# A change to a kernel

A Trainium2 kernel in raw Bass. Each change is traced through the code before it is run; then its result is given, and at the end why.

## The inputs

From the reference program:

~~~python
kernel_name = 'mk_conv_attn_hybrid_d2_conv_nchw512_r4_e61d72'
~~~

The reference program's inputs, by name, type and shape:

~~~text
x: float32 [32, 128, 32, 32]
L0_conv_norm_w: float32 [128]
L0_conv_norm_b: float32 [128]
L0_conv_qkv_w: float32 [384, 128]
L0_conv_qkv_b: float32 [384]
L0_conv_proj_w: float32 [128, 128]
L0_conv_proj_b: float32 [128]
L1_attn_wq_s: float32 [128, 128]
L1_attn_wk_s: float32 [128, 128]
L1_attn_wv_r: float32 [128, 32]
L1_attn_wq_r: float32 [128, 128]
L1_attn_wk_ret: float32 [16, 16]
L1_attn_w_out: float32 [128, 128]
L1_ffn_qidx: int32 [128, 128]
L1_ffn_scales: float32 [1024]
L1_ffn_W: float32 [128, 128]
~~~

## The kernel

This version passes the check below. Parts that the changes do not touch are left out, as marked.

~~~python
from contextlib import ExitStack
import numpy as np
import concourse.bass as bass
from concourse import mybir
F32 = mybir.dt.float32
F32R = mybir.dt.float32r
I32 = mybir.dt.int32
ALU = mybir.AluOpType
ACT = mybir.ActivationFunctionType
AXIS = mybir.AxisListType
P = 128
HALF = 512
HEADS = 8
HEAD_DIM = 16
RETRIEVERS = 2
PAIRS = HEADS // 2
GROUP = 4
QUAD = 32
GROUPS_L0 = 8
EPS = 1e-5
EXP_ARG_MAX = 80.0
NF4 = [-1.0, -0.6961928009986877, -0.5250730514526367, -0.39491748809814453, -0.28444138169288635,
       -0.18477343022823334, -0.09105003625154495, 0.0, 0.07958029955625534, 0.16093020141124725,
       0.24611230194568634, 0.33791524171829224, 0.44070982933044434, 0.5626170039176941,
       0.7229568362236023, 1.0]
NF4_BLOCK = 16
VECTOR_LINKS = 36
BANKS = 6
VECTOR_LOAD = {"turn_den": 0.4, "gate_arg": 2.2, "retrieve": 1.6, "out1": 3.5, "ffn": 2, "ln2_stats": 1.5,
               "ln1_stats": 1.5, "ln1_apply": 0.3, "ln2_apply": 0.3, "q0": 2.2, "k0": 2.2, "q1": 2, "k1": 2,
               "x_tokens": 2, "value0": 1.2, "max0": 2, "norm_stats": 2}
LAST_STEP_LOAD = 5
TENSOR_LOAD = {"den": 1.8, "turn_den": 0.9, "turn_u": 0.5, "rqk": 1.7, "mixed_channels": 0.9, "out1": 1.7, "ln2_channels": 0.9,
               "ffn": 1.7, "result": 0.9, "score0": 0.9, "value0": 1.75, "ln1_channels": 0.9, "q1": 1.7, "k1": 1.7,
               "rv": 1.7, "q0": 1.7, "k0": 1.7, "v0": 1.7, "max0": 0.45, "x_tokens": 0.9, "max_rows0": 0.9,
               "max_rows1": 0.45, "values": 0.95}
VALUES_AT = 0.3
SCORES_AT = 0.08
SCORES_SPREAD = 0.18
AHEAD = {"TAIL": -1, "HEAD": 0, "FRONT": 1, "NEXT": 2}
def banks_of(stage):
    return {
        "norm_group_mean": 1, "norm_group_var": 1, "q0": 2, "k0": 2, "v0": 2, "max0": 2, "max_rows0": 2,
        "score0": 1, "x_tokens": 2, "value0": 1, "ln1_channels": 2, "q1": 2, "k1": 2, "rv": 2,
        "scores": 1, "max1": 1, "max_rows1": 1, "rqk": 2, "den": 1, "mixed_channels": 2, "out1": 2,
        "ln2_channels": 2, "ffn": 2, "result": 2,
    }.get(stage, 0)
def schedule():
    steps = [[] for _ in range(32)]
    def put(step, image, stage, arg=0):
        steps[step].append((image, stage, arg))
    for phase in range(4):
        start = 8 * ((phase + 1) % 4)
        image = "HEAD" if phase < 3 else "TAIL"
        put(start + 1, image, "evict_u", phase)
        put(start + 1, image, "den", phase)
        turn = start + (2 if phase == 3 else 3)
        put(turn, image, "turn_den", phase)
        put(turn, image, "turn_u", phase)
        put(turn, image, "gate_arg", phase)
        put(turn + 1, image, "gate", phase)
        put(turn + 1, image, "retrieve", phase)
    put(1, "HEAD", "take_values")
    put(3, "HEAD", "rqk")
    put(4, "TAIL", "mixed_channels")
    put(5, "TAIL", "out1")
    put(5, "TAIL", "ln2_stats")
    for n in range(4):
        put(7 + n // 2, "TAIL", "ln2_apply", n)
        put(18, "FRONT", "ln1_apply", n)
    put(9, "TAIL", "ln2_channels")
    put(10, "TAIL", "ffn")
    put(12, "TAIL", "result")
    for n, step in enumerate((29, 30, 30, 31, 31, 0, 0, 1, 8, 9, 10, 11, 11, 12, 12, 13)):
        put(step, "NEXT" if step > 16 else "FRONT", "score0", n)
    for n, step in enumerate((2, 4, 6, 7, 13, 14, 15, 16)):
        put(step, "FRONT", "value0", n)
    put(16, "FRONT", "ln1_stats")
    put(19, "FRONT", "ln1_channels")
    put(20, "FRONT", "q1")
    put(21, "FRONT", "k1")
    put(23, "FRONT", "rv")
    put(15, "NEXT", "norm_stats")
    put(18, "NEXT", "norm_group_mean")
    put(19, "NEXT", "norm_group_var")
    put(20, "NEXT", "norm_apply")
    put(21, "NEXT", "q0")
    put(22, "NEXT", "k0")
    put(24, "NEXT", "v0")
    for n, step in enumerate((23, 23, 23, 24, 24, 25, 26, 26)):
        put(step, "NEXT", "max0", n)
    put(26, "NEXT", "x_tokens")
    put(28, "NEXT", "max_rows0")
    in_turn = []
    for phase in range(4):
        eight = range(8 * phase, 8 * phase + 8)
        ahead = (phase + 1) % 4
        image = "HEAD" if ahead else "FRONT"
        load = [sum(VECTOR_LOAD.get(stage, 0) for _, stage, _ in steps[step]) for step in eight]
        load[7] += LAST_STEP_LOAD
# ... lines 101 to 105 left out
        for n, step in enumerate(eight):
            maxima = [(image, "max1", (ahead, use)) for use in range(first, first + count[n])]
            first += count[n]
            early = [other for other in steps[step] if other[1] in ("gate", "evict_u", "take_values")]
            placed = [(0.0, one) for one in early]
            total = sum(TENSOR_LOAD.get(stage, 0) for _, stage, _ in steps[step]) or 1
            at = 0.0
            for one in steps[step]:
                if one[1] == "max_rows0":
                    placed.append((0.95, one))
                elif one[1] == "ln1_apply":
                    placed.append((0.1 + 0.22 * one[2], one))
                elif one[1] == "ln2_apply":
                    placed.append(((0.5, 0.65, 0.15, 0.35)[one[2]], one))
                elif one not in early:
                    placed.append((at / total, one))
                    at += TENSOR_LOAD.get(one[1], 0)
            behind = ("HEAD", "values", step - 1) if step else ("TAIL", "values", 31)
            placed.append((VALUES_AT if n else 0.02, behind))
# ... lines 125 to 132 left out
    def __init__(self):
        self.taken = 0
        self.looped = 0
    def take(self):
        bank, before = self.taken % BANKS, self.taken // BANKS + self.looped
        self.taken += 1
        return bank, before
    def skip(self, stage):
        self.taken += banks_of(stage)
class Links:
    def __init__(self, sem):
        self.sem = sem
        self.count = 0
        self.looped = 0
    def next(self):
        self.count += 1
        return self.count + self.looped
def wait(engine, sem, value):
    if not isinstance(value, int) or value > 0:
        engine.wait_ge(sem, value)
def in_order(engine, steps, images, stages, banks=None, links=None, first=None):
    def image_of(b, kinds):
        if first:
            first(b)
        for step in steps:
            for kind, stage, arg in step:
                if kind in kinds:
                    if stage in stages:
                        stages[stage](b + AHEAD[kind], arg)
                    elif banks:
                        banks.skip(stage)
    image_of(-2, ("NEXT",))
    image_of(-1, ("FRONT", "NEXT"))
    image_of(0, ("HEAD", "FRONT", "NEXT"))
    banks_per_image = sum(banks_of(stage) for step in steps for _, stage, _ in step)
    assert banks_per_image % BANKS == 0
    before = links.count if links else 0
    with engine.Fori(1, images - 2) as b:
        if banks:
            banks.looped = (b - 1) * (banks_per_image // BANKS)
        if links:
            links.looped = (b - 1) * VECTOR_LINKS
        image_of(b, tuple(AHEAD))
    if links:
        assert links.count - before == VECTOR_LINKS, links.count - before
        links.looped = (images - 4) * VECTOR_LINKS
    if banks:
        banks.looped = (images - 4) * (banks_per_image // BANKS)
    image_of(images - 2, ("HEAD", "TAIL", "FRONT"))
    image_of(images - 1, ("HEAD", "TAIL"))
    image_of(images, ("TAIL",))
def build(nc, x, norm_w, norm_b, qkv_w, qkv_b, proj_w, proj_b, wq_s, wk_s, wv_r, wq_r, wk_ret, w_out,
          qidx, scales, ffn_w, y):
    images, _, height, width = x.shape
    tokens = height * width
    tiles = tokens // P
    halves = tokens // HALF
    tiles_per_half = HALF // P
    scale0 = float(P) ** -0.5
    scale1 = float(HEAD_DIM) ** -0.5
    ring = 4
    phases = (HEADS // GROUP) * halves
    steps_per_image = phases * tiles
    adds = tiles - 2
    uses_per_phase = GROUP * tiles_per_half * halves
    stack_incs = 16 * 3 * 3 * (PAIRS // 2)
    x_dram = x.rearrange("b c h w -> b c (h w)")
    y_dram = y.rearrange("b c h w -> b c (h w)")
    with ExitStack() as ctx:
        def sb(name, shape, dtype=F32):
            return ctx.enter_context(nc.sbuf_tensor(name, shape, dtype))
        def psum(name, shape):
            return ctx.enter_context(nc.psum_tensor(name, shape, F32))
        def sem(name):
            return ctx.enter_context(nc.semaphore(name))
        ps_u = psum("ps_u", [P, HALF])
        ps_tok = psum("ps_tok", [P, HALF])
        ps_bank = psum("ps_bank", [P, BANKS, HALF])
        ident = sb("ident", [P, P])
        group_mean = sb("group_mean", [P, P])
        ones = sb("ones", [P, P])
        first_row = sb("first_row", [P, P], F32R)
        p0 = sb("p0", [P, tiles, HALF])
        setup_tiles = p0[:, :, :].rearrange("p a (b n) -> p (a b) n", n=P)
        qkv_rows = setup_tiles[:, 0:3, :]
        proj_rows, ffn_rows, wq_r_sb, wk_ret_blocks = (setup_tiles[:, n, :] for n in range(3, 7))
        bias_v, proj_bias, q_value, lora, lora_part = (setup_tiles[:, n, :] for n in range(7, 12))
        q_index = setup_tiles[:, 12, :].bitcast(I32)
# ... lines 221 to 228 left out
        wv_r_sb = sb("wv_r_sb", [P, RETRIEVERS * HEAD_DIM])
        wv_sb = sb("wv_sb", [P, 4, QUAD])
        w_out_sb = sb("w_out_sb", [P, P])
        norm_cols = sb("norm_cols", [P, 2])
# ... lines 233 to 262 left out
        rqk = sb("rqk", [P, tiles, P])
        p1 = sb("p1", [P, ring, GROUP, HALF])
        p_sum = sb("p_sum", [P, GROUP, HALF])
# ... lines 266 to 292 left out
        with nc.Block() as block:
            @block.sync
            def _(sp):
# ... lines 296 to 305 left out
                for to, source in loads:
                    sp.dma_start(to, source).then_inc(weights_loaded, 16)
                with nc.allow_non_contiguous_dma(reason="384 biases, once"):
                    sp.dma_start(qkv_bias[:, :], qkv_b.rearrange("(t o) -> o t", o=P)).then_inc(weights_loaded, 16)
# ... lines 310 to 316 left out
                def link(instruction):
                    instruction.then_inc(links.sem, 1)
                    pool.wait_ge(links.sem, links.next())
# ... lines 320 to 369 left out
                def link(instruction):
                    instruction.then_inc(links.sem, 1)
                    dve.wait_ge(links.sem, links.next())
# ... lines 373 to 399 left out
        def all_images():
# ... lines 401 to 411 left out
            value0_added = sem("value0_added")
            rqk_ready = sem("rqk_ready")
            den_inv_ready = sem("den_inv_ready")
            out1_added = sem("out1_added")
            dve_link = sem("dve_link")
            moments_ready = sem("moments_ready")
            spread_ready = sem("spread_ready")
            var_ready = [sem(f"var{n}_ready") for n in range(3)]
            rstd_ready = [sem(f"rstd{n}_ready") for n in range(3)]
            h_ready = sem("h_ready")
            hi_ready = [sem(f"hi{n}_ready") for n in range(2)]
            lo_ready = [sem(f"lo{n}_ready") for n in range(2)]
            v0_ready = sem("v0_ready")
            p0_ready = sem("p0_ready")
            x_used = sem("x_used")
            shift_ready = [sem(f"shift{n}_ready") for n in range(2)]
            normed_ready = [sem(f"normed{n}_ready") for n in range(2)]
            channels_ready = [sem(f"channels{n}_ready") for n in range(3)]
            rv_next_ready = sem("rv_next_ready")
            rv_ready = sem("rv_ready")
            p1_ready = sem("p1_ready")
            p1_summed = sem("p1_summed")
            values_done = sem("values_done")
            u_evicted = sem("u_evicted")
            p_sum_used = sem("p_sum_used")
            den_evicted = sem("den_evicted")
            gate_arg_ready = sem("gate_arg_ready")
            gate_exp_ready = sem("gate_exp_ready")
            mixed_ready = sem("mixed_ready")
            result_ready = sem("result_ready")
            out_ready = sem("out_ready")
            maxed = [sem(f"maxed{n}") for n in range(2)]
            max_ready = [sem(f"max{n}_ready") for n in range(2)]
            max_row_ready = [sem(f"max_row{n}_ready") for n in range(2)]
            stacked = [sem(f"stacked{n}") for n in range(2)]
            def sync_program(sp):
                def load(b):
                    wait(sp, x_used, halves * b)
                    sp.dma_start(x_sb[:, :], x_dram[bass.ds(b, 1), :, :].rearrange("b c n -> (b c) n"))\
                      .then_inc(x_loaded, 16)
                def stack(b, group):
                    sp.wait_ge(lo_ready[1], 2 * halves * (b + 1))
                    wait(sp, p1_ready, GROUP * (steps_per_image * (b - 1) + (group + 1) * steps_per_image // 2))
                    for pair in range(group * PAIRS // 2, (group + 1) * PAIRS // 2):
                        for part, (q_part, k_part) in enumerate(((q_hi, k_hi), (q_hi, k_lo), (q_lo, k_hi))):
                            sp.dma_start(q_stack[part * QUAD:(part + 1) * QUAD, pair, :].bitcast(F32),
                                         q_part[1][pair * QUAD:(pair + 1) * QUAD, :].bitcast(F32))\
                              .then_inc(stacked[group], 16)
                            for n in range(2):
                                at, row = pair * QUAD + n * HEAD_DIM, part * QUAD + n * HEAD_DIM
                                sp.dma_start(k_stack[row:row + HEAD_DIM, 2 * pair + n, :].bitcast(F32),
                                             k_part[1][at:at + HEAD_DIM, :].bitcast(F32))\
                                  .then_inc(stacked[group], 16)
                def store(b):
                    sp.wait_ge(out_ready, halves * (b + 1))
                    sp.dma_start(y_dram[bass.ds(b, 1), :, :].rearrange("b c n -> (b c) n"), out_sb[:, :])\
                      .then_inc(stored, 16)
                def hold(b):
                    sp.wait_ge(value0_added, tiles * (b + 1))
                    wait(sp, tokens_taken, 16 * b)
                    sp.dma_start(t_held[:, :, :], t_front[:, :, :]).then_inc(tokens_held, 16)
                def take(b):
                    sp.wait_ge(tokens_held, 16 * (b + 1))
                    wait(sp, out_ready, halves * b)
                    sp.dma_start(t_core[:, :, :], t_held[:, :, :]).then_inc(tokens_taken, 16)
                load(0)
# ... lines 478 to 501 left out
                take(images - 1)
                store(images - 1)
                sp.wait_ge(stored, 16 * (images + 1))
            def gpsimd_program(pool):
                def rstd0(b, arg):
                    pool.wait_ge(var_ready[0], b + 1)
                    pool.tensor_tensor(scale_shift0[:, 0:1], group0[:, 3:4], minus_half[:, 0:1], ALU.pow)\
                        .then_inc(rstd_ready[0], 1)
                def rstd_shift(n):
                    def stage(b, arg):
                        pool.wait_ge(var_ready[n + 1], b + 1)
                        pool.tensor_tensor(rstd1[:, n, :], var1[:, n, :], minus_half[:, 0:tiles], ALU.pow)\
                            .then_inc(rstd_ready[n + 1], 1)
                        pool.wait_ge(rstd_ready[n + 1], b + 1)
                        pool.tensor_tensor(shift1[:, n, :], mean1[:, n, :], rstd1[:, n, :], ALU.mult)\
                            .then_inc(shift_ready[n], 1)
                    return stage
                pool.memset(start_mark[:, :], 0.0).then_inc(stored, 16)
                def add_weights(b, step):
                    phase, key_tile = divmod(step, tiles)
                    if not 1 <= key_tile <= adds:
                        return
                    pool.wait_ge(p1_ready, GROUP * (steps_per_image * b + step + 1))
                    if key_tile == 1:
                        wait(pool, p_sum_used, phases * b + phase)
                    else:
                        pool.wait_ge(p1_summed, adds * (phases * b + phase) + key_tile - 1)
                    before = p1[:, (step - 1) % ring, :, :] if key_tile == 1 else p_sum[:, :, :]
                    pool.tensor_tensor(p_sum[:, :, :], before, p1[:, step % ring, :, :], ALU.add)\
                        .then_inc(p1_summed, 1)
                in_order(pool, steps, images, {"values": add_weights, "norm_group_var": rstd0,
                                               "ln1_stats": rstd_shift(0), "ln2_stats": rstd_shift(1)})
            def tensor_program(pe):
                banks = Banks()
                readers = []
                uses_before = []
                def open_bank(reader, value, *awaited):
                    bank, _ = banks.take()
                    if len(readers) >= BANKS and not any(readers[-BANKS][0] is sem for sem in awaited):
                        pe.wait_ge(*readers[-BANKS])
                    readers.append((reader, value))
                    return ps_bank[:, bank, :], bank_filled[bank]
                def first_of_image(b):
                    looped = not isinstance(b, int)
                    if looped or b == 0:
                        uses_before.append(len(readers))
                    if looped or b == images - 2:
                        image_0 = readers[slice(*uses_before)]
                        for reader, value in image_0[-BANKS:]:
                            each = sum(other is reader for other, _ in image_0)
                            readers.append((reader, value + (b - 1) * each))
                def group_mean_of(b, arg):
                    pe.wait_ge(moments_ready, b + 1)
                    out, filled = open_bank(spread_ready, 2 * (b + 1))
                    pe.matmul(out[:, 0:2], group_mean[:, :], moment0[:, :], start=True, stop=True)\
                      .then_inc(filled, 1)
                def group_var_of(b, arg):
                    pe.wait_ge(spread_ready, 2 * (b + 1))
                    out, filled = open_bank(var_ready[0], b + 1)
                    pe.matmul(out[:, 0:1], group_mean[:, :], spread0[:, :], start=True, stop=True)\
                      .then_inc(filled, 1)
                def project(weight, source, ready, count, reader, per_image, order):
                    def stage(b, arg):
                        pe.wait_ge(ready, count * (b + 1))
                        for half in range(halves):
                            out, filled = open_bank(reader, per_image * b + order + half + 1, ready)
                            pe.matmul(out, weight, source[:, half * HALF:(half + 1) * HALF],
                                      start=True, stop=True).then_inc(filled, 1)
                    return stage
                def project_tokens(weight, source, ready, count, reader):
                    def stage(b, arg):
                        pe.wait_ge(ready, count * (b + 1))
                        for half in range(halves):
                            out, filled = open_bank(reader, halves * b + half + 1, ready)
                            for i in range(tiles_per_half):
                                at = half * HALF + i * P
                                last = pe.matmul(out[:, i * P:(i + 1) * P], source[:, at:at + P], weight,
                                                 start=True, stop=True)
                            last.then_inc(filled, 1)
                    return stage
                def project_values(b, arg):
                    pe.wait_ge(channels_ready[0], halves * (b + 1))
                    for half in range(halves):
                        out, filled = open_bank(rv_next_ready, halves * b + half + 1, channels_ready[0])
                        for i in range(tiles_per_half):
                            at = (half * tiles_per_half + i) * P
                            last = pe.matmul(out[:, i * QUAD:i * QUAD + P], channels[:, at:at + P],
                                             wv_sb[:, :, :].rearrange("c a n -> c (a n)"), start=True, stop=True)
                        last.then_inc(filled, 1)
                def turn(source, ready, count, reader):
                    def stage(b, arg):
                        pe.wait_ge(ready, count * (b + 1))
                        for half in range(halves):
                            out, filled = open_bank(reader, halves * b + half + 1, ready)
                            for i in range(tiles_per_half):
                                last = pe.transpose(out[:, i * P:(i + 1) * P],
                                                    source[:, half * tiles_per_half + i, :], ident[:, :])
                            last.then_inc(filled, 1)
                    return stage
                def max0(b, i):
                    if i == 0:
                        pe.wait_ge(lo_ready[0], 2 * halves * (b + 1))
                    for half in range(halves):
                        out, filled = open_bank(maxed[0], halves * (tiles * b + i) + half + 1,
                                                *((lo_ready[0],) if i == 0 else ()))
                        pe.matmul(out, q_hi[0][:, i * P:(i + 1) * P], k_hi[0][:, half * HALF:(half + 1) * HALF],
                                  start=True, stop=True).then_inc(filled, 1)
                def max_rows0(b, arg):
                    pe.wait_ge(max_ready[0], b + 1)
                    for half in range(halves):
                        out, filled = open_bank(max_row_ready[0], halves * b + half + 1)
                        for i in range(tiles_per_half):
                            last = pe.transpose(out[0:QUAD, i * P:(i + 1) * P],
                                                max_cols0[:, half * tiles_per_half + i, :], ident[:, :])
                        last.then_inc(filled, 1)
                def score0(b, n):
                    half, key_tile = divmod(n, tiles)
                    if n == 0:
                        pe.wait_ge(max_row_ready[0], halves * (b + 1))
                    out, filled = open_bank(p0_ready, halves * tiles * b + n + 1, *((max_row_ready[0],) if n == 0 else ()))
                    keys, queries = slice(key_tile * P, (key_tile + 1) * P), slice(half * HALF, (half + 1) * HALF)
                    pe.matmul(out, k_hi[0][:, keys], q_hi[0][:, queries], start=True, stop=False)
                    pe.matmul(out, k_hi[0][:, keys], q_lo[0][:, queries], start=False, stop=False)
                    pe.matmul(out, first_row[:, :], max_row0[:, queries], start=False, stop=False)
                    pe.matmul(out, k_lo[0][:, keys], q_hi[0][:, queries], start=False, stop=True).then_inc(filled, 1)
                def value0(b, query_tile):
                    awaited = ()
                    if query_tile % tiles_per_half == 0:
# ... lines 630 to 632 left out
                        awaited = (v0_ready, p0_ready)
                    out, filled = open_bank(value0_added, tiles * b + query_tile + 1, *awaited)
                    at = query_tile % tiles_per_half * P
                    for key_tile in range(tiles):
                        last = pe.matmul(out[:, 0:P + 1], p0[:, key_tile, at:at + P], v0[:, key_tile, :],
                                         start=(key_tile == 0), stop=(key_tile == tiles - 1))
                    last.then_inc(filled, 1)
                def max1(b, arg):
                    phase, use = arg
                    group, q_half = divmod(phase, halves)
                    if use == 0:
                        pe.wait_ge(stacked[group], stack_incs * (b + 1))
                    i, n, half = use // (GROUP * halves), use // halves % GROUP, use % halves
                    head, at = group * GROUP + n, (q_half * tiles_per_half + i) * P
                    out, filled = open_bank(maxed[1], uses_per_phase * (phases * b + phase) + use + 1)
                    pe.matmul(out, q_stack[0:3 * QUAD, head // 2, at:at + P],
                              k_stack[0:3 * QUAD, head, half * HALF:(half + 1) * HALF],
                              start=True, stop=True).then_inc(filled, 1)
                def max_rows1(b, phase):
                    pe.wait_ge(max_ready[1], phases * b + phase + 1)
                    out, filled = open_bank(max_row_ready[1], phases * b + phase + 1)
                    for i in range(tiles_per_half):
                        last = pe.transpose(out[0:QUAD, i * P:(i + 1) * P], max_cols1[:, i, :], ident[:, :])
                    last.then_inc(filled, 1)
                def scores(b, arg):
                    step, n = arg
                    phase, key_tile = divmod(step, tiles)
                    group, half = divmod(phase, halves)
                    queries, keys = slice(half * HALF, (half + 1) * HALF), slice(key_tile * P, (key_tile + 1) * P)
                    awaited = ()
                    if key_tile == 0 and n == 0:
                        pe.wait_ge(max_row_ready[1], phases * b + phase + 1)
                        awaited = (max_row_ready[1],)
                    out, filled = open_bank(p1_ready, GROUP * (steps_per_image * b + step) + n + 1, *awaited)
                    head = GROUP * group + n
                    pe.matmul(out, k_stack[:, head, keys], q_stack[:, head // 2, queries], start=True, stop=True)\
                      .then_inc(filled, 1)
                def sum_values(b, step):
                    phase, key_tile = divmod(step, tiles)
                    if step == 0:
                        pe.wait_ge(rv_ready, b + 1)
                    if key_tile == 0:
                        wait(pe, u_evicted, phases * b + phase)
                    pe.wait_ge(p1_ready, GROUP * (steps_per_image * b + step + 1))
                    for n in range(GROUP):
                        last = pe.matmul(ps_u[n * QUAD:(n + 1) * QUAD, :], rv[:, key_tile, :],
                                         p1[:, step % ring, n, :], start=(key_tile == 0),
                                         stop=(key_tile == tiles - 1))
                    last.then_inc(values_done, 1)
                def den(b, phase):
                    pe.wait_ge(p1_summed, adds * (phases * b + phase + 1))
                    out, filled = open_bank(den_evicted, phases * b + phase + 1)
                    last_weights = p1[:, (phase * tiles + tiles - 1) % ring, :, :]
                    for source in (p_sum, last_weights):
                        for n in range(GROUP):
                            last = pe.matmul(out[n * QUAD:(n + 1) * QUAD, :], ones[:, 0:QUAD], source[:, n, :],
                                             start=(source is p_sum), stop=(source is last_weights))
                        last.then_inc(p_sum_used if source is p_sum else filled, 1)
                def turn_den(b, phase):
                    pe.wait_ge(den_evicted, phases * b + phase + 1)
                    wait(pe, mixed_ready, phases * b + phase)
                    for i in range(tiles_per_half):
                        last = pe.transpose(ps_tok[:, i * P:(i + 1) * P], den_sb[:, i * P:(i + 1) * P], ident[:, :])
                    last.then_inc(turned_den, 1)
                def turn_u(b, phase):
                    pe.wait_ge(u_evicted, phases * b + phase + 1)
                    pe.wait_ge(den_inv_ready, phases * b + phase + 1)
                    for i in range(tiles_per_half):
                        last = pe.transpose(ps_tok[:, i * P:(i + 1) * P], u_sb[:, i * P:(i + 1) * P], ident[:, :])
                    last.then_inc(turned_u, 1)
                stages = {
                    "norm_group_mean": group_mean_of, "norm_group_var": group_var_of,
                    "q0": project(qk_w[:, 0, :], work, h_ready, 1, lo_ready[0], 2 * halves, 0),
                    "k0": project(qk_w[:, 1, :], work, h_ready, 1, lo_ready[0], 2 * halves, halves),
                    "v0": project_tokens(value_w[:, :], work, h_ready, 1, v0_ready),
                    "max0": max0, "max_rows0": max_rows0, "score0": score0,
                    "x_tokens": turn(x_sb[:, :].rearrange("c (i n) -> c i n", n=P), x_loaded, 16, x_used),
                    "value0": value0,
                    "ln1_channels": turn(work_tok, normed_ready[0], 4, channels_ready[0]),
                    "q1": project(wq_sb[:, :], channels, channels_ready[0], halves, lo_ready[1], 2 * halves, 0),
                    "k1": project(wk_sb[:, :], channels, channels_ready[0], halves, lo_ready[1], 2 * halves, halves),
                    "rv": project_values,
                    "max1": max1, "max_rows1": max_rows1,
                    "rqk": project_tokens(gate_w[:, :], channels, channels_ready[0], halves, rqk_ready),
                    "scores": scores, "values": sum_values, "den": den, "turn_den": turn_den, "turn_u": turn_u,
                    "mixed_channels": turn(mixed, mixed_ready, phases, channels_ready[1]),
                    "out1": project_tokens(w_out_sb[:, :], channels, channels_ready[1], halves, out1_added),
                    "ln2_channels": turn(work_tok, normed_ready[1], 4, channels_ready[2]),
                    "ffn": project_tokens(ffn_w_sb[:, :], channels, channels_ready[2], halves, result_ready),
                    "result": turn(t_core, result_ready, halves, out_ready),
                }
                in_order(pe, steps, images, stages, banks, first=first_of_image)
            def scalar_program(act):
                banks = Banks()
                def read_bank():
                    bank, before = banks.take()
                    act.wait_ge(bank_filled[bank], before + 1)
                    return ps_bank[:, bank, :]
                def halves_to(of_half, ready):
                    def stage(b, arg):
                        for half in range(halves):
                            bank = read_bank()
                            to, columns = of_half(half)
                            act.copy(to, columns(bank)).then_inc(ready, 1)
                    return stage
                def norm_group_mean(b, arg):
                    bank = read_bank()
                    act.activation(spread0[:, :], bank[:, 0:1], ACT.Square, scale=float(2 * halves), bias=minus_sum0[:, :])\
                       .then_inc(spread_ready, 1)
                    act.copy(group0[:, 0:1], bank[:, 0:1]).then_inc(group_read, 1)
                    act.activation(group0[:, 1:2], bank[:, 1:2], ACT.Identity, bias=eps_col[:, :])\
                       .then_inc(spread_ready, 1)
                def norm_group_var(b, arg):
                    bank = read_bank()
                    act.wait_ge(spread_ready, 2 * (b + 1))
                    act.activation(group0[:, 3:4], bank[:, 0:1], ACT.Identity, scale=1.0 / (2 * halves) ** 2,
                                   bias=group0[:, 1:2])\
                       .then_inc(var_ready[0], 1)
# ... lines 751 to 764 left out
                def upper_part(to, layer):
                    def stage(b, arg):
                        if layer:
                            for group in range(2):
                                wait(act, stacked[group], stack_incs * b)
                        for half in range(halves):
                            bank = read_bank()
                            at = slice(half * HALF, (half + 1) * HALF)
                            bias = 0.0 if layer else qkv_bias[:, (0 if to is q_hi[0] else 1):(1 if to is q_hi[0] else 2)]
                            act.activation(to[:, at], bank, ACT.Identity, bias=bias)\
                               .then_inc(hi_ready[layer], 1)
                    return stage
                def v0_part(half):
                    return (v0[:, half * tiles_per_half:(half + 1) * tiles_per_half, 0:P],
                            lambda bank: bank.rearrange("p (i c) -> p i c", c=P))
                def channels_part(half):
                    return channels[:, half * HALF:(half + 1) * HALF], lambda bank: bank
                def rv_values(b, arg):
                    for half in range(halves):
                        columns = read_bank()[:, 0:tiles_per_half * QUAD].rearrange("p (i n) -> p i n", n=QUAD)
                        act.copy(rv_next[:, half * tiles_per_half:(half + 1) * tiles_per_half, :], columns)\
                           .then_inc(rv_next_ready, 1)
                def score0(b, n):
                    if n % tiles == 0:
                        wait(act, value0_added, tiles_per_half * (halves * b + n // tiles))
                    act.activation(p0[:, n % tiles, :], read_bank(), ACT.Exp, scale=scale0).then_inc(p0_ready, 1)
                def max_rows0(b, arg):
                    for half in range(halves):
                        act.copy(max_row0[0:QUAD, half * HALF:(half + 1) * HALF], read_bank()[0:QUAD, :])\
                           .then_inc(max_row_ready[0], 1)
                def max_rows1(b, phase):
                    group, half = divmod(phase, halves)
                    pairs = slice(group * GROUP // 2, (group + 1) * GROUP // 2)
                    act.copy(q_stack[3 * QUAD:, pairs, half * HALF:(half + 1) * HALF],
                             read_bank()[0:QUAD, :].unsqueeze(1).broadcast_to([QUAD, GROUP // 2, HALF]))\
                       .then_inc(max_row_ready[1], 1)
                def rqk_part(half):
                    return (rqk[:, half * tiles_per_half:(half + 1) * tiles_per_half, :],
                            lambda bank: bank.rearrange("p (i c) -> p i c", c=P))
                def normalise(n, source):
                    def stage(b, part):
                        if part == 0:
                            act.wait_ge(shift_ready[n], b + 1)
                        for i in range(part * tiles // 4, (part + 1) * tiles // 4):
                            last = act.activation(work_tok[:, i, :], source[:, i, :], ACT.Identity,
                                                  scale=rstd1[:, n, i:i + 1], bias=shift1[:, n, i:i + 1])
                        last.then_inc(normed_ready[n], 1)
                    return stage
                def take_values(b, arg):
                    act.wait_ge(rv_next_ready, halves * (b + 1))
                    wait(act, values_done, steps_per_image * b)
                    act.copy(rv[:, :, :], rv_next[:, :, :]).then_inc(rv_ready, 1)
                def weights(b, arg):
                    step, n = arg
                    done = steps_per_image * b + step
                    if n == 0:
                        wait(act, values_done, done - ring + 1)
                        phase, key_tile = divmod(step - ring, tiles)
                        if key_tile <= adds:
                            wait(act, p1_summed, adds * (phases * b + phase) + max(key_tile, 1))
                        else:
                            wait(act, den_evicted, phases * b + phase + 1)
                    act.activation(p1[:, step % ring, n, :], read_bank(), ACT.Exp, scale=scale1)\
                       .then_inc(p1_ready, 1)
                def evict_u(b, phase):
                    act.wait_ge(values_done, tiles * (phases * b + phase + 1))
                    act.copy(u_sb[:, :], ps_u[:, :]).then_inc(u_evicted, 1)
                def den(b, phase):
                    act.copy(den_sb[:, :], read_bank()).then_inc(den_evicted, 1)
                def gate(b, phase):
                    act.wait_ge(gate_arg_ready, phases * b + phase + 1)
                    act.activation(gate_exp[:, :, 0], gate_top[:, :], ACT.Exp, scale=-scale1)\
                       .then_inc(gate_exp_ready, 1)
                def result(b, arg):
                    act.wait_ge(stored, 16 * (b + 1))
                    for half in range(halves):
                        bank = read_bank()
                        act.copy(out_sb[:, half * HALF:(half + 1) * HALF], bank)\
                           .then_inc(out_ready, 1)
                stages = {
                    "norm_group_mean": norm_group_mean, "norm_group_var": norm_group_var, "norm_apply": norm_apply,
                    "q0": upper_part(q_hi[0], 0), "k0": upper_part(k_hi[0], 0),
                    "v0": halves_to(v0_part, v0_ready), "score0": score0,
                    "ln1_channels": halves_to(channels_part, channels_ready[0]),
                    "q1": upper_part(q_hi[1], 1), "k1": upper_part(k_hi[1], 1),
                    "rv": rv_values,
                    "max_rows0": max_rows0, "max_rows1": max_rows1, "take_values": take_values,
                    "ln1_apply": normalise(0, t_front), "ln2_apply": normalise(1, t_core),
                    "rqk": halves_to(rqk_part, rqk_ready), "den": den,
                    "scores": weights, "evict_u": evict_u, "gate": gate,
                    "mixed_channels": halves_to(channels_part, channels_ready[1]),
                    "ln2_channels": halves_to(channels_part, channels_ready[2]), "result": result,
                }
                in_order(act, steps, images, stages, banks)
            def vector_program(dve):
                banks, links = Banks(), Links(dve_link)
                def link(instruction):
                    instruction.then_inc(links.sem, 1)
                    dve.wait_ge(links.sem, links.next())
                def read_bank():
                    bank, before = banks.take()
                    dve.wait_ge(bank_filled[bank], before + 1)
                    return ps_bank[:, bank, :]
                def norm_stats(b, arg):
                    dve.wait_ge(x_loaded, 16 * (b + 1))
                    for half in range(halves):
                        dve.bn_stats(stat0[:, half, :], x_sb[:, half * HALF:(half + 1) * HALF])\
                           .then_inc(moment_link, 1)
                    dve.wait_ge(moment_link, halves * (b + 1))
                    dve.tensor_reduce(minus_sum0[:, :], stat0[:, :, 1:6:3], AXIS.XY, ALU.add, negate=True)
                    dve.bn_aggr(moment0[:, :], stat0[:, :, :]).then_inc(moments_ready, 1)
                def lower_part(hi, lo, layer):
# ... lines 877 to 891 left out
                def max0(b, i):
                    for half in range(halves):
                        dve.tensor_reduce(max_part0[:, i, half:half + 1], read_bank(), AXIS.X, ALU.max)\
                           .then_inc(maxed[0], 1)
                    if i == tiles - 1:
                        dve.wait_ge(maxed[0], halves * tiles * (b + 1))
                        dve.tensor_reduce(max_cols0[:, :, 0], max_part0[:, :, :], AXIS.X, ALU.max, negate=True)\
                           .then_inc(max_ready[0], 1)
                def max1(b, arg):
                    phase, use = arg
                    i, n, half = use // (GROUP * halves), use // halves % GROUP, use % halves
                    dve.tensor_reduce(max_part1[:, i, n, half:half + 1], read_bank(), AXIS.X, ALU.max)\
                       .then_inc(maxed[1], 1)
                    if use == uses_per_phase - 1:
                        dve.wait_ge(maxed[1], uses_per_phase * (phases * b + phase + 1))
                        dve.tensor_reduce(max_cols1[:, :, 0:GROUP], max_part1[:, :, :, :], AXIS.X, ALU.max,
                                          negate=True).then_inc(max_ready[1], 1)
                def x_tokens(b, arg):
                    wait(dve, tokens_held, 16 * b)
                    for half in range(halves):
                        bank = read_bank()
                        at = slice(half * tiles_per_half, (half + 1) * tiles_per_half)
                        dve.tensor_tensor(t_front[:, at, :], bank.rearrange("p (i c) -> p i c", c=P),
                                          token_bias[:, :].unsqueeze(1).broadcast_to([P, tiles_per_half, P]),
                                          ALU.add).then_inc(x_used, 1)
# ... lines 917 to 930 left out
                def layer_norm_stats(n):
                    def stage(b, arg):
                        for i in range(tiles):
                            last = dve.bn_aggr(moment1[:, n, i, 0:2], stat1[:, n, i, :].rearrange("p (a c) -> p a c", a=1))
                        link(last)
                        dve.tensor_reduce(mean1[:, n, :], moment1[:, n, :, 0:1], AXIS.X, ALU.add, negate=True)
                        dve.tensor_reduce(var1[:, n, :], moment1[:, n, :, 1:3], AXIS.X, ALU.add)\
                           .then_inc(var_ready[n + 1], 1)
                    return stage
                def turn_den(b, phase):
                    dve.wait_ge(turned_den, phases * b + phase + 1)
                    den_rows = ps_tok[:, :].rearrange("p (m r) -> p m r", r=QUAD)[:, :, 0]
                    dve.reciprocal(den_inv[:, :], den_rows).then_inc(den_inv_ready, 1)
                u_rows = ps_tok[:, :].rearrange("p (m r) -> p m r", r=QUAD)
                wide = [P, tiles_per_half * GROUP, HEAD_DIM]
                def gate_arg(b, phase):
                    group, half = divmod(phase, halves)
                    if phase == 0:
                        dve.wait_ge(rqk_ready, halves * (b + 1))
                    dve.wait_ge(den_inv_ready, phases * b + phase + 1)
                    dve.wait_ge(turned_u, phases * b + phase + 1)
                    link(dve.tensor_tensor(u_rows, u_rows, den_inv[:, :].unsqueeze(2).broadcast_to(
                        [P, tiles_per_half * GROUP, QUAD]), ALU.mult))
# ... lines 954 to 958 left out
                    link(dve.tensor_reduce(gate_sum[:, :, 0], prod[:, 0, :, :], AXIS.X, ALU.add))
                    dve.tensor_reduce(gate_top[:, :], gate_sum[:, :, :], AXIS.X, ALU.max).then_inc(gate_arg_ready, 1)
                def retrieve(b, phase):
                    group, half = divmod(phase, halves)
                    dve.wait_ge(gate_exp_ready, phases * b + phase + 1)
                    link(dve.tensor_reduce(gate_den[:, :], gate_exp[:, :, :], AXIS.X, ALU.add))
                    link(dve.reciprocal(gate_part[:, :], gate_den[:, :]))
                    link(dve.tensor_tensor(prod[:, 1, :, :], u_rows[:, :, HEAD_DIM:],
                                           gate_part[:, :].unsqueeze(2).broadcast_to(wide), ALU.mult))
                    if phase == 0:
                        wait(dve, channels_ready[1], halves * b)
                    to = mixed[:, half * tiles_per_half:(half + 1) * tiles_per_half,
                               group * GROUP * HEAD_DIM:(group + 1) * GROUP * HEAD_DIM]
# ... lines 972 to 1006 left out
                def _(sp):
                    sync_program(sp)
                @block.gpsimd
                def _(pool):
                    gpsimd_program(pool)
                @block.tensor
                def _(pe):
                    tensor_program(pe)
                @block.scalar
                def _(act):
                    scalar_program(act)
                @block.vector
                def _(dve):
                    vector_program(dve)
        all_images()
_INS = ["x", "L0_conv_norm_w", "L0_conv_norm_b", "L0_conv_qkv_w", "L0_conv_qkv_b", "L0_conv_proj_w",
        "L0_conv_proj_b", "L1_attn_wq_s", "L1_attn_wk_s", "L1_attn_wv_r", "L1_attn_wq_r", "L1_attn_wk_ret",
        "L1_attn_w_out", "L1_ffn_qidx", "L1_ffn_scales", "L1_ffn_W"]
def kernel(**inputs):
# ... lines 1026 to 1029 left out
    for name in _INS:
        a = np.ascontiguousarray(inputs[name])
        arrays[f"in_{name}"] = a
        args.append(nc.dram_tensor(f"in_{name}", a.shape, mybir.dt.from_np(a.dtype), kind="ExternalInput").ap())
    shape = inputs["x"].shape
    args.append(nc.dram_tensor("out_y", shape, F32, kind="ExternalOutput").ap())
    build(nc, *args)
    result = run_bass_kernel_spmd(nc, [arrays], core_ids=[0])
    return result.results[0]["out_y"]
~~~

## The check

Each version is built for the chip and then run in the instruction-level simulator with its race detector on. The run must end, and the outputs must be finite and agree with the reference within bounds. A version can fail by a data race, a semaphore race, a deadlock, NaN or inf, wrong values, a read of memory that it has not written, or a refusal by the build. The simulator fills memory that was never written with NaN and refuses most reads of bytes that still belong to an earlier tile.

## Change 1, to the kernel above

~~~diff
--- before.py
+++ after.py
@@ -30,7 +30,7 @@
                "ln1_stats": 1.5, "ln1_apply": 0.3, "ln2_apply": 0.3, "q0": 2.2, "k0": 2.2, "q1": 2, "k1": 2,
                "x_tokens": 2, "value0": 1.2, "max0": 2, "norm_stats": 2}
 LAST_STEP_LOAD = 5
-TENSOR_LOAD = {"den": 1.8, "turn_den": 0.9, "turn_u": 0.5, "rqk": 1.7, "mixed_channels": 0.9, "out1": 1.7, "ln2_channels": 0.9,
+TENSOR_LOAD = {"den": 0.9, "turn_den": 0.9, "turn_u": 0.5, "rqk": 1.7, "mixed_channels": 0.9, "out1": 1.7, "ln2_channels": 0.9,
                "ffn": 1.7, "result": 0.9, "score0": 0.9, "value0": 1.75, "ln1_channels": 0.9, "q1": 1.7, "k1": 1.7,
                "rv": 1.7, "q0": 1.7, "k0": 1.7, "v0": 1.7, "max0": 0.45, "x_tokens": 0.9, "max_rows0": 0.9,
                "max_rows1": 0.45, "values": 0.95}
@@ -53,8 +53,8 @@
         start = 8 * ((phase + 1) % 4)
         image = "HEAD" if phase < 3 else "TAIL"
         put(start + 1, image, "evict_u", phase)
-        put(start + 1, image, "den", phase)
-        turn = start + (2 if phase == 3 else 3)
+        put(start + 2, image, "den", phase)
+        turn = start + (3 if phase == 3 else 4)
         put(turn, image, "turn_den", phase)
         put(turn, image, "turn_u", phase)
         put(turn, image, "gate_arg", phase)
@@ -62,15 +62,15 @@
         put(turn + 1, image, "retrieve", phase)
     put(1, "HEAD", "take_values")
     put(3, "HEAD", "rqk")
-    put(4, "TAIL", "mixed_channels")
-    put(5, "TAIL", "out1")
-    put(5, "TAIL", "ln2_stats")
+    put(5, "TAIL", "mixed_channels")
+    put(6, "TAIL", "out1")
+    put(6, "TAIL", "ln2_stats")
     for n in range(4):
-        put(7 + n // 2, "TAIL", "ln2_apply", n)
+        put(8 + n // 2, "TAIL", "ln2_apply", n)
         put(18, "FRONT", "ln1_apply", n)
-    put(9, "TAIL", "ln2_channels")
-    put(10, "TAIL", "ffn")
-    put(12, "TAIL", "result")
+    put(10, "TAIL", "ln2_channels")
+    put(11, "TAIL", "ffn")
+    put(13, "TAIL", "result")
     for n, step in enumerate((29, 30, 30, 31, 31, 0, 0, 1, 8, 9, 10, 11, 11, 12, 12, 13)):
         put(step, "NEXT" if step > 16 else "FRONT", "score0", n)
     for n, step in enumerate((2, 4, 6, 7, 13, 14, 15, 16)):
@@ -193,7 +193,7 @@
     ring = 4
     phases = (HEADS // GROUP) * halves
     steps_per_image = phases * tiles
-    adds = tiles - 2
+    adds = tiles - 1
     uses_per_phase = GROUP * tiles_per_half * halves
     stack_incs = 16 * 3 * 3 * (PAIRS // 2)
     x_dram = x.rearrange("b c h w -> b c (h w)")
@@ -433,7 +433,6 @@
             p1_summed = sem("p1_summed")
             values_done = sem("values_done")
             u_evicted = sem("u_evicted")
-            p_sum_used = sem("p_sum_used")
             den_evicted = sem("den_evicted")
             gate_arg_ready = sem("gate_arg_ready")
             gate_exp_ready = sem("gate_exp_ready")
@@ -523,7 +522,7 @@
                         return
                     pool.wait_ge(p1_ready, GROUP * (steps_per_image * b + step + 1))
                     if key_tile == 1:
-                        wait(pool, p_sum_used, phases * b + phase)
+                        wait(pool, den_evicted, phases * b + phase)
                     else:
                         pool.wait_ge(p1_summed, adds * (phases * b + phase) + key_tile - 1)
                     before = p1[:, (step - 1) % ring, :, :] if key_tile == 1 else p_sum[:, :, :]
@@ -682,12 +681,10 @@
                 def den(b, phase):
                     pe.wait_ge(p1_summed, adds * (phases * b + phase + 1))
                     out, filled = open_bank(den_evicted, phases * b + phase + 1)
-                    last_weights = p1[:, (phase * tiles + tiles - 1) % ring, :, :]
-                    for source in (p_sum, last_weights):
-                        for n in range(GROUP):
-                            last = pe.matmul(out[n * QUAD:(n + 1) * QUAD, :], ones[:, 0:QUAD], source[:, n, :],
-                                             start=(source is p_sum), stop=(source is last_weights))
-                        last.then_inc(p_sum_used if source is p_sum else filled, 1)
+                    for n in range(GROUP):
+                        last = pe.matmul(out[n * QUAD:(n + 1) * QUAD, :], ones[:, 0:QUAD], p_sum[:, n, :],
+                                         start=True, stop=True)
+                    last.then_inc(filled, 1)
                 def turn_den(b, phase):
                     pe.wait_ge(den_evicted, phases * b + phase + 1)
                     wait(pe, mixed_ready, phases * b + phase)
@@ -820,10 +817,7 @@
                     if n == 0:
                         wait(act, values_done, done - ring + 1)
                         phase, key_tile = divmod(step - ring, tiles)
-                        if key_tile <= adds:
-                            wait(act, p1_summed, adds * (phases * b + phase) + max(key_tile, 1))
-                        else:
-                            wait(act, den_evicted, phases * b + phase + 1)
+                        wait(act, p1_summed, adds * (phases * b + phase) + max(key_tile, 1))
                     act.activation(p1[:, step % ring, n, :], read_bank(), ACT.Exp, scale=scale1)\
                        .then_inc(p1_ready, 1)
                 def evict_u(b, phase):
~~~

### Trace

1. Hunks in order.
 - `TENSOR_LOAD["den"]` 1.8 to 0.9: positions of stages inside a step.
 - `schedule()`: den from start+1 to start+2. Turn stages go from start+3 to start+4, and for phase 3 from start+2 to start+3. Gate and retrieve follow at turn+1.
 - TAIL stages: mixed_channels 5, out1 and ln2_stats 6, ln2_apply 8 and 9, ln2_channels 10, ffn 11, result 13.
 - `adds = tiles - 1`: counts of `p1_summed`.
 - `p_sum_used` removed; the pool's key_tile 1 waits `den_evicted`.
 - `den`: four matmuls from `p_sum` only, one ps_bank bank.
 - `weights`: one `p1_summed` wait, the `den_evicted` branch gone.

2. Sizes. `score0` has 16 entries = halves * tiles, and the 8 `value0` entries give tiles = 8, so halves = 2, phases = 4, steps_per_image = 32, adds = 7. ps_bank keeps 6 banks. The change leaves `banks_of` alone and only moves stages, so `banks_per_image % BANKS` and the 36 links are unchanged.

3. The `p1_summed` counts. Pool adds at key_tile 1..7, one increment each: 7 per phase. Phase 0 of image 0: key_tile 1 waits `den_evicted` 0 (skipped), key_tile 2 waits 0+1, key_tile 7 waits 6. Phase 1 key_tile 2 waits 7+1 = 8. `den` waits 7*(4b+phase+1): 7, 14, 21, 28. These match the increments.

4. Ring reuse in `weights`. Step 4: divmod(0,8) = (0,0), value max(0,1) = 1, the add that reads tile 0. Step 11: divmod(7,8) = (0,7), value 7, the add that reads tile 7. Steps 0..3 of image 0: -7+4..-7+7, at most 0, skipped. At b = 1, step 3 asks 28-7+7 = 28, the last add of image 0. The removed branch protected den's read of `last_weights`; den no longer reads p1, and values' reads stay covered by `values_done`.

5. Is `p_sum` overwritten while den reads it? Pool key_tile 1 waits `den_evicted >= 4b+phase`. ACT increments that after `bank_filled`, which the last den matmul increments, and matmuls complete in program order. The write of key_tile 1 also follows key_tile 7 of the prior phase, because den waited for it. This is ordered.

6. Could this form a cycle? Pool key_tile 1 of a phase sits at list step start+2 and needs den of the previous phase, at start+2 on PE and ACT. Den needs pool key_tile 7, at list step start. ACT's first need of the new phase's key_tile 1 is `weights` for step start+4. The exact placement of scores is left out, but `values` of step-1 in each step suggests that scores precede by no more than about a step. No cycle appears in the printed lines.

7. The den matmuls: outputs at partitions 0, 32, 64, 96, lhsT `ones[:, 0:32]`, rhs 512 fp32 columns, start and stop both set. Each group owns its own quadrant, so a clear in one leaves the others; the Trainium skill's PSUM page gives the zero region as bank × written quadrants. Legal.

8. ps_tok and the staging buffers under the new steps. `turn_den` waits `mixed_ready` of the previous phase: phase 3's retrieve is at step 4, phase 0's turn_den at 12. `u_sb` is rewritten by evict_u after `values_done` of the next phase, later in PE order than turn_u. `den_sb` is rewritten after the next den matmul, later than turn_den. All ordered.

9. The TAIL chain: retrieve phase 3 at 4, mixed_channels 5, out1 6, ln2_apply 8 and 9, ln2_channels 10, ffn 11, result 13. `channels` is rewritten at 5 after rqk read it at 3, then at 10 after out1, then at 19 after ffn, each behind a PE matmul issued later than the reads. `work_tok` is read at 10 and rewritten at 18 by ACT, which had waited on the filled banks of step 10. `result` moves from 12 to 13, still before hold's need at 16. The sync order is left out.

10. The single buffer `rqk = sb("rqk", [P, tiles, P])`. It is written by ACT in stage "rqk": `put(3, "HEAD", "rqk")`, through `halves_to(rqk_part, rqk_ready)`. It is consumed in `gate_arg`, which at phase 0 does `dve.wait_ge(rqk_ready, halves * (b + 1))`; the reading lines are partly left out, but that wait has no other purpose there, and all four phases use the values of one image. Phase 3 of image b-1 (TAIL) is its last reader. Is it still finished before ACT writes rqk for image b?

11. Before the change: gate_arg phase 3 stood at step 2, and gate phase 3 at step 3. "gate" is in `early`, placed at 0.0. ACT ran `act.wait_ge(gate_arg_ready, 4b+4)` there before the rqk stage of step 3. That wait was what ordered the ACT write after the DVE read.

12. After the change: turn = 0+3 = 3, so turn_den, turn_u and gate_arg of TAIL phase 3 lie in step 3, and gate lies in step 4. rqk stays in step 3. Printed loads for step 3: turn_den at 0, turn_u at 0.9/3.1 = 0.29, gate_arg at 1.4/3.1 = 0.45, rqk at 1.4/3.1 = 0.45. ACT reaches rqk in step 3 having waited only for `gate_arg_ready` of phase 2, at step 29.

13. Does some other wait stand in? ACT's stage does `act.wait_ge(bank_filled[bank], before + 1)` and `act.copy(to, columns(bank))`, nothing more. PE's stage waits `channels_ready[0]` and `readers[-BANKS]`. The bank uses six back are earlier in the list than rqk, thus at the latest readers placed before or level with gate_arg, and gate_arg takes no bank. A `maxed[1]` value from there precedes gate_arg on DVE. turn_u precedes rqk on PE, yet `turned_u` is what starts gate_arg, not its end. ACT's `weights` waits only on pool and PE. No path leads from gate_arg phase 3's read to the ACT write.

14. Concrete trip: b = 1. DVE reads rqk of image 0 (phase 3, half 1, tiles 4..7) after turned_u = 4, a multiply on ps_tok and a link. ACT copies image 1's second half into `rqk[:, 4:8, :]` once its bank fills. The two overlap with no semaphore between them. If ACT wins, the gates of image 0 would also take wrong values.

15. Weighing: the new sum counts, ring waits and `p_sum` guard close. The missing order on `rqk` holds on every schedule as an unordered pair, and the detector meets it at the first TAIL phase 3 that runs with a HEAD, before any output comparison. The forecast is a data race on `rqk` between ACT's write and the vector engine's read.

Verdict before the run: it fails with a data race (chance of passing: 5 in 100).

### Result

The version failed with a data race.

~~~text
RaceCondition: Single-core race (core 0)
WRITE(rqk) without proper synchronization with prior op READ(rqk) which is DVE instruction #403, but this WRITE is only synchronized with DVE instructions through #399.
Prior Instruction I-9434 : DVE TensorTensor wait:S[dve_link]>=R[DVE_tmp_9431] out=[dt.float32@prod_set:[[512, 128], [1, 256]]] in=[dt.float32@ps_tok_set+16:[[512, 128], [32, 16], [1, 16]], dt.float32@rqk_set+576:[[1024, 128], [128, 4], [1, 64]]] op=AluOpType.mult  update:S[dve_link]++1
Current Instruction I-7130 : ACT TensorCopy wait:S[bank0_filled]>=R[Activation_tmp_7127] out=[dt.float32@rqk_set+512:[[1024, 128], [1, 512]]] in=[dt.float32@ps_bank_set:[[3072, 128], [1, 512]]]  update:S[rqk_ready]++1
~~~

## Why change 1 failed

Another version passed the same check. Against the failing version:

~~~diff
--- before.py
+++ after.py
@@ -61,10 +61,10 @@
         put(turn + 1, image, "gate", phase)
         put(turn + 1, image, "retrieve", phase)
     put(1, "HEAD", "take_values")
-    put(3, "HEAD", "rqk")
+    put(5, "HEAD", "rqk")
     put(5, "TAIL", "mixed_channels")
     put(6, "TAIL", "out1")
-    put(6, "TAIL", "ln2_stats")
+    put(7, "TAIL", "ln2_stats")
     for n in range(4):
         put(8 + n // 2, "TAIL", "ln2_apply", n)
         put(18, "FRONT", "ln1_apply", n)
~~~

The printed pair is DVE's multiply reading `rqk_set+576` (4 tiles of 64 columns from tile 4, so group 1, half 1: phase 3) and ACT's copy writing `rqk_set+512`, 512 elements, which is the second half of `rqk`. The reader is `gate_arg` of the TAIL image; the writer is stage "rqk" of the HEAD image. `rqk` is one buffer.

In the kernel before the change, phase 3 had `gate_arg` at step 2 and `gate` at step 3, placed early. ACT's `act.wait_ge(gate_arg_ready, phases * b + phase + 1)` therefore preceded the rqk copy at step 3. The change made turn 3 and gate 4 but left `put(3, "HEAD", "rqk")`. ACT then copies after its own `bank_filled` wait only, and DVE is known finished only through #399, short of #403.

`put(5, "HEAD", "rqk")` puts the copy after gate at step 4, so the old wait orders the pair again. It is a cure, and it still precedes the first reader, phase 0 at step 12. Moving ln2_stats touches neither access.

The rule comes from the message; the Trainium skill's architecture overview also calls unsynchronised concurrent access to one memory a real hazard. On a chip, a late DVE would read the next image's values (not run).

The trace in hindsight. The forecast was right. Steps 10 to 13 decided it: the old order came from `gate` at step 3 standing before rqk, and with gate at 4 nothing replaces it. Step 14 even names the reported half, `rqk[:, 4:8, :]`, and the phase 3 read. Step 12's positions recount as 0.9/3.1 = 0.29 and 1.4/3.1 = 0.45. Step 6 guessed how far scores run ahead, and step 13 took the relative order of bank uses near the 0.45 tie, where the sorting lines are left out; the message's #399 against #403 settles step 13's doubt. The passing version keeps the new `p1_summed` counts and the den from `p_sum` alone, so steps 3 to 7 stand in the simulator.

To carry over. When a stage is moved later in a hand-made schedule, list each wait in it that also ordered other stages on that engine, and check that every single-buffered tensor is still rewritten after the wait that proves its last read.
